# Reordering of the step schedule at the end of the first layer and of the weight loads on the sync queue

A Trainium2 kernel in raw Bass, reviewed for correctness before it was run.

## The reference

~~~python
import numpy as np
import jax
import jax.numpy as jnp
def _softmax(x, axis=-1):
    return jax.nn.softmax(x, axis=axis)
def _gelu(x):
    return jax.nn.gelu(x, approximate=True)
def _silu(x):
    return jax.nn.silu(x)
def _sigmoid(x):
    return jax.nn.sigmoid(x)
def _layernorm(x, axis=-1, eps=1e-05):
    m = jnp.mean(x, axis=axis, keepdims=True)
    v = jnp.var(x, axis=axis, keepdims=True)
    return (x - m) / jnp.sqrt(v + eps)
def _scatter_add(tgt, idx, src, axis=0):
    return tgt.at[idx].add(src)
def _segment_sum(src, seg, n):
    return jax.ops.segment_sum(src, seg, n)
kernel_name = 'mk_pixart_seq_d2_seqx_r4_8d52cf'
def setup_inputs(seed: int=0):
    np.random.seed(seed)
    _w = jnp.asarray
    def _rec_inputs():
        import jax
        import jax.numpy as jnp
        _rk = jax.random.key(seed)
        x = -0.0003929 + 0.9999 * jax.random.normal(jax.random.fold_in(_rk, 1), (2, 1024, 256), jnp.float32)
        _lenS = 1024 - jax.random.randint(jax.random.fold_in(_rk, 7), (2,), 0, max(1, 1024 // 4) + 1, jnp.int32)
        _lenS2 = 154 - jax.random.randint(jax.random.fold_in(_rk, 8), (2,), 0, max(1, 154 // 4) + 1, jnp.int32)
        _ctx_1024P = jax.random.normal(jax.random.fold_in(_rk, 11), (2, 16, 256), jnp.float32)
        _ctx_1024c = jax.random.dirichlet(jax.random.fold_in(_rk, 511), 0.3 * jnp.ones((16,), jnp.float32), (2, 154))
        _ctx_1024t = jnp.einsum('bsk,bkd->bsd', _ctx_1024c, _ctx_1024P)
        _ctx_1024t = _ctx_1024t * jax.lax.rsqrt(jnp.mean(jnp.square(_ctx_1024t)) + 1e-12) * 0.953939
        ctx_1024 = -1.39393e-06 + 0.999914 * (_ctx_1024t + 0.3 * jax.random.normal(jax.random.fold_in(_rk, 611), (2, 154, 256), jnp.float32))
        cond_1024 = -0.00920427 + 1.00102 * jax.random.normal(jax.random.fold_in(_rk, 12), (2, 256), jnp.float32)
        return (x, ctx_1024, cond_1024)
    x, ctx_1024, cond_1024 = _rec_inputs()
    def _L0_xcond_setup():
        import jax, jax.numpy as jnp
        import numpy as np
        EPS = 1e-05
        def _ada_ln(x, c, W_ss, b_ss):
            mu = jnp.mean(x, axis=-1, keepdims=True)
            var = jnp.mean((x - mu) ** 2, axis=-1, keepdims=True)
            h = (x - mu) / jnp.sqrt(var + EPS)
            ss = jax.nn.silu(c) @ W_ss + b_ss
            scale, bias = jnp.split(ss, 2, axis=-1)
            return (1.0 + scale)[:, None, :] * h + bias[:, None, :]
        key = jax.random.key(seed)
        ks = jax.random.split(key, 12)
        B, Lq, Lkv, H = (8, 512, 128, 256)
        s = 0.02
        return {'x_q': jax.random.normal(ks[0], (B, Lq, H), jnp.float32), 'x_kv': jax.random.normal(ks[1], (B, Lkv, H), jnp.float32), 't_vec': jax.random.normal(ks[2], (B, H), jnp.float32), 'Wq': jax.random.normal(ks[3], (H, H), jnp.float32) * s, 'bq': jnp.zeros((H,), jnp.float32), 'Wkv': jax.random.normal(ks[4], (H, 2 * H), jnp.float32) * s, 'bkv': jnp.zeros((2 * H,), jnp.float32), 'Wp': jax.random.normal(ks[5], (H, H), jnp.float32) * s, 'bp': jnp.zeros((H,), jnp.float32), 'Wss_q': jax.random.normal(ks[6], (H, 2 * H), jnp.float32) * s, 'bss_q': jnp.zeros((2 * H,), jnp.float32), 'Wss_kv': jax.random.normal(ks[7], (H, 2 * H), jnp.float32) * s, 'bss_kv': jnp.zeros((2 * H,), jnp.float32)}
    _L0_xcond_all = _L0_xcond_setup()
    _L0_xcond_in = {k: v for k, v in _L0_xcond_all.items() if k in ('Wq', 'bq', 'Wkv', 'bkv', 'Wp', 'bp', 'Wss_q', 'bss_q', 'Wss_kv', 'bss_kv')}
    del _L0_xcond_all
    def _L1_xcond_setup():
        import jax, jax.numpy as jnp
        import numpy as np
        H = 256
        RH = 2 * H
        E = 3
        B, T, P = (8, 512, 64)
        LN_EPS = 1e-05
        def _layer_norm(x, gamma, beta):
            mu = jnp.mean(x, axis=-1, keepdims=True)
            var = jnp.mean(jnp.square(x - mu), axis=-1, keepdims=True)
            return (x - mu) * jax.lax.rsqrt(var + LN_EPS) * gamma + beta
        key = jax.random.key(seed)
        ks = jax.random.split(key, 24)
        s = lambda fan_in: 1.0 / np.sqrt(fan_in)
        inp = {'mix_hidden_states': jax.random.normal(ks[0], (B, T, H), jnp.float32), 'global_anchor': jax.random.normal(ks[1], (B, H), jnp.float32), 'prototype_bank': jax.random.normal(ks[2], (B, P, H), jnp.float32), 'ln_gamma': jnp.ones((H,), jnp.float32), 'ln_beta': jnp.zeros((H,), jnp.float32), 'Wq': jax.random.normal(ks[3], (H, H), jnp.float32) * s(H), 'Wk': jax.random.normal(ks[4], (H, H), jnp.float32) * s(H), 'Wv': jax.random.normal(ks[5], (H, H), jnp.float32) * s(H), 'router_W': jax.random.normal(ks[6], (3 * H, E), jnp.float32) * s(3 * H), 'router_b': jnp.zeros((E,), jnp.float32), 'e_w1': jax.random.normal(ks[7], (E, 3 * H, RH), jnp.float32) * s(3 * H), 'e_b1': jnp.zeros((E, RH), jnp.float32), 'e_w2': jax.random.normal(ks[8], (E, RH, H), jnp.float32) * s(RH), 'e_b2': jnp.zeros((E, H), jnp.float32), 'gate_w1': jax.random.normal(ks[9], (3 * H, H), jnp.float32) * s(3 * H), 'gate_b1': jnp.zeros((H,), jnp.float32), 'gate_w2': jax.random.normal(ks[10], (H, H), jnp.float32) * s(H), 'gate_b2': jnp.zeros((H,), jnp.float32), 'out_w': jax.random.normal(ks[11], (H, H), jnp.float32) * s(H), 'out_b': jnp.zeros((H,), jnp.float32)}
        return inp
    _L1_xcond_all = _L1_xcond_setup()
    _L1_xcond_in = {k: v for k, v in _L1_xcond_all.items() if k in ('ln_gamma', 'ln_beta', 'Wq', 'Wk', 'Wv', 'router_W', 'router_b', 'e_w1', 'e_b1', 'e_w2', 'e_b2', 'gate_w1', 'gate_b1', 'gate_w2', 'gate_b2', 'out_w', 'out_b')}
    del _L1_xcond_all
    return {'x': x, 'ctx_1024': ctx_1024, 'cond_1024': cond_1024, 'L0_xcond_Wq': _L0_xcond_in['Wq'], 'L0_xcond_bq': _L0_xcond_in['bq'], 'L0_xcond_Wkv': _L0_xcond_in['Wkv'], 'L0_xcond_bkv': _L0_xcond_in['bkv'], 'L0_xcond_Wp': _L0_xcond_in['Wp'], 'L0_xcond_bp': _L0_xcond_in['bp'], 'L0_xcond_Wss_q': _L0_xcond_in['Wss_q'], 'L0_xcond_bss_q': _L0_xcond_in['bss_q'], 'L0_xcond_Wss_kv': _L0_xcond_in['Wss_kv'], 'L0_xcond_bss_kv': _L0_xcond_in['bss_kv'], 'L1_xcond_ln_gamma': _L1_xcond_in['ln_gamma'], 'L1_xcond_ln_beta': _L1_xcond_in['ln_beta'], 'L1_xcond_Wq': _L1_xcond_in['Wq'], 'L1_xcond_Wk': _L1_xcond_in['Wk'], 'L1_xcond_Wv': _L1_xcond_in['Wv'], 'L1_xcond_router_W': _L1_xcond_in['router_W'], 'L1_xcond_router_b': _L1_xcond_in['router_b'], 'L1_xcond_e_w1': _L1_xcond_in['e_w1'], 'L1_xcond_e_b1': _L1_xcond_in['e_b1'], 'L1_xcond_e_w2': _L1_xcond_in['e_w2'], 'L1_xcond_e_b2': _L1_xcond_in['e_b2'], 'L1_xcond_gate_w1': _L1_xcond_in['gate_w1'], 'L1_xcond_gate_b1': _L1_xcond_in['gate_b1'], 'L1_xcond_gate_w2': _L1_xcond_in['gate_w2'], 'L1_xcond_gate_b2': _L1_xcond_in['gate_b2'], 'L1_xcond_out_w': _L1_xcond_in['out_w'], 'L1_xcond_out_b': _L1_xcond_in['out_b']}
def reference(x, ctx_1024, cond_1024, L0_xcond_Wq, L0_xcond_bq, L0_xcond_Wkv, L0_xcond_bkv, L0_xcond_Wp, L0_xcond_bp, L0_xcond_Wss_q, L0_xcond_bss_q, L0_xcond_Wss_kv, L0_xcond_bss_kv, L1_xcond_ln_gamma, L1_xcond_ln_beta, L1_xcond_Wq, L1_xcond_Wk, L1_xcond_Wv, L1_xcond_router_W, L1_xcond_router_b, L1_xcond_e_w1, L1_xcond_e_b1, L1_xcond_e_w2, L1_xcond_e_b2, L1_xcond_gate_w1, L1_xcond_gate_b1, L1_xcond_gate_w2, L1_xcond_gate_b2, L1_xcond_out_w, L1_xcond_out_b):
    import jax
    import jax.numpy as jnp
    def _L0_xcond_ref(x_q, x_kv, t_vec, Wq, bq, Wkv, bkv, Wp, bp, Wss_q, bss_q, Wss_kv, bss_kv):
        import jax, jax.numpy as jnp
        import numpy as np
        EPS = 1e-05
        def _ada_ln(x, c, W_ss, b_ss):
            mu = jnp.mean(x, axis=-1, keepdims=True)
            var = jnp.mean((x - mu) ** 2, axis=-1, keepdims=True)
            h = (x - mu) / jnp.sqrt(var + EPS)
            ss = jax.nn.silu(c) @ W_ss + b_ss
            scale, bias = jnp.split(ss, 2, axis=-1)
            return (1.0 + scale)[:, None, :] * h + bias[:, None, :]
        B, Lq, H = x_q.shape
        Lkv = x_kv.shape[1]
        nh = 16
        dh = H // nh
        xq = _ada_ln(x_q, t_vec, Wss_q, bss_q)
        xkv = _ada_ln(x_kv, t_vec, Wss_kv, bss_kv)
        q = (xq @ Wq + bq).reshape(B, Lq, nh, dh)
        kv = (xkv @ Wkv + bkv).reshape(B, Lkv, 2, nh, dh)
        k = kv[:, :, 0]
        v = kv[:, :, 1]
        scores = jnp.einsum('bqhd,bkhd->bhqk', q, k) / jnp.sqrt(jnp.float32(dh))
        attn = jax.nn.softmax(scores, axis=-1)
        out = jnp.einsum('bhqk,bkhd->bqhd', attn, v).reshape(B, Lq, H)
        return x_q + (out @ Wp + bp)
    def _L1_xcond_ref(mix_hidden_states, global_anchor, prototype_bank, ln_gamma, ln_beta, Wq, Wk, Wv, router_W, router_b, e_w1, e_b1, e_w2, e_b2, gate_w1, gate_b1, gate_w2, gate_b2, out_w, out_b):
        import jax, jax.numpy as jnp
        import numpy as np
        H = 256
        RH = 2 * H
        E = 3
        B, T, P = (8, 512, 64)
        LN_EPS = 1e-05
        def _layer_norm(x, gamma, beta):
            mu = jnp.mean(x, axis=-1, keepdims=True)
            var = jnp.mean(jnp.square(x - mu), axis=-1, keepdims=True)
            return (x - mu) * jax.lax.rsqrt(var + LN_EPS) * gamma + beta
        x = mix_hidden_states
        nx = _layer_norm(x, ln_gamma, ln_beta)
        q = nx @ Wq
        k = prototype_bank @ Wk
        v = prototype_bank @ Wv
        scores = jnp.einsum('bth,bph->btp', q, k) * H ** (-0.5)
        weights = jax.nn.softmax(scores, axis=-1)
        evidence = jnp.einsum('btp,bph->bth', weights, v)
        anchor = jnp.broadcast_to(global_anchor[:, None, :], nx.shape)
        combined = jnp.concatenate([nx, evidence, anchor], axis=-1)
        router_logits = combined @ router_W + router_b
        router_probs = jax.nn.softmax(router_logits, axis=-1)
        h = jax.nn.silu(jnp.einsum('btc,ecr->bter', combined, e_w1) + e_b1)
        expert_out = jnp.einsum('bter,erh->bteh', h, e_w2) + e_b2
        routed = jnp.sum(expert_out * router_probs[..., None], axis=-2)
        g = jax.nn.sigmoid(jax.nn.silu(combined @ gate_w1 + gate_b1) @ gate_w2 + gate_b2)
        refined_delta = g * (routed @ out_w + out_b)
        return x + refined_delta
    x = _L0_xcond_ref(x, ctx_1024, cond_1024, L0_xcond_Wq, L0_xcond_bq, L0_xcond_Wkv, L0_xcond_bkv, L0_xcond_Wp, L0_xcond_bp, L0_xcond_Wss_q, L0_xcond_bss_q, L0_xcond_Wss_kv, L0_xcond_bss_kv)
    x = _L1_xcond_ref(x, cond_1024, ctx_1024, L1_xcond_ln_gamma, L1_xcond_ln_beta, L1_xcond_Wq, L1_xcond_Wk, L1_xcond_Wv, L1_xcond_router_W, L1_xcond_router_b, L1_xcond_e_w1, L1_xcond_e_b1, L1_xcond_e_w2, L1_xcond_e_b2, L1_xcond_gate_w1, L1_xcond_gate_b1, L1_xcond_gate_w2, L1_xcond_gate_b2, L1_xcond_out_w, L1_xcond_out_b)
    return x
_drawn_inputs = setup_inputs
def setup_inputs(seed=0):
    import zlib
    import numpy as np
    out = dict(_drawn_inputs(seed))
    spreads = {'L0_xcond_bq': (0.0, 2.0),
     'L0_xcond_bkv': (0.0, 0.1),
     'L0_xcond_bp': (0.0, 0.1),
     'L0_xcond_bss_q': (0.0, 2.0),
     'L0_xcond_bss_kv': (0.0, 0.65),
     'L1_xcond_ln_gamma': (1.0, 0.588),
     'L1_xcond_ln_beta': (0.0, 0.607),
     'L1_xcond_router_b': (0.0, 0.413),
     'L1_xcond_e_b1': (0.0, 0.419),
     'L1_xcond_e_b2': (0.0, 0.1),
     'L1_xcond_gate_b1': (0.0, 0.8),
     'L1_xcond_gate_b2': (0.0, 0.8),
     'L1_xcond_out_b': (0.0, 0.1)}
    factors = {'L0_xcond_Wq': 8.0, 'L0_xcond_Wss_q': 8.0}
    for name, (base, spread) in spreads.items():
        noise = np.random.default_rng([zlib.crc32(name.encode()), seed]).standard_normal(out[name].shape)
        drawn = base * np.exp(spread * noise) if base else spread * noise
        out[name] = jnp.asarray(drawn.astype(out[name].dtype))
    for name, factor in factors.items():
        out[name] = (out[name] * factor).astype(out[name].dtype)
    return out
~~~

## The kernel before

This version deadlocked:

~~~text
DeadlockException: Deadlock detected!
simulate(): machine quiescent with 8 timeline(s) still parked — deadlock:
  core 0 I-1586: parked on SemWait { wait: SyncWait { sync_type: semaphore, id: 182, ant_name: Some("m_hi"), wait_mode: sem_ge_imm, wait_value: Some(1), wait_reg: None }, receive_overhead_ns: 7 }
  core 0 I-1588: parked on DeviceAcquire { device: Engine { engine: DVE, component: WAIT_STAGE }, role: OTHER, parts: DeviceParts { mask: 65535, mode: 0 } }
  core 0 I-1590: parked on DeviceAcquire { device: Engine { engine: DVE, component: WAIT_STAGE }, role: OTHER, parts: DeviceParts { mask: 65535, mode: 0 } }
  core 0 I-200: parked on SemWait { wait: SyncWait { sync_type: semaphore, id: 205, ant_name: Some("y_used"), wait_mode: sem_ge_imm, wait_value: Some(9), wait_reg: None }, receive_overhead_ns: 8 }
  core 0 I-3557: parked on SemWait { wait: SyncWait { sync_type: semaphore, id: 114, ant_name: Some("ld_w1e"), wait_mode: sem_ge_imm, wait_value: Some(16), wait_reg: None }, receive_overhead_ns: 12 }
  core 0 I-579: parked on SemWait { wait: SyncWait { sync_type: semaphore, id: 181, ant_name: Some("m_mm"), wait_mode: sem_ge_imm, wait_value: Some(1), wait_reg: None }, receive_overhead_ns: 8 }
  core 0 I-581: parked on DeviceAcquire { device: Engine { engine: Activation, component: WAIT_STAGE }, role: OTHER, parts: DeviceParts { mask: 65535, mode: 0 } }
[cut]
~~~

Parts that the change does not touch are left out, as marked.

~~~python
from contextlib import ExitStack
import numpy as np
import concourse.bass as bass
from concourse import mybir
F32 = mybir.dt.float32
F32R = mybir.dt.float32r
I32 = mybir.dt.int32
ALU = mybir.AluOpType
ACT = mybir.ActivationFunctionType
AXX = mybir.AxisListType.X
P = 128
B, LQ, D = 2, 1024, 256
LK = 154
NH, DH = 16, 16
KC = D // P
CT = 512
NC = B * LQ // CT
CPB = NC // B
TJ = CT // P
GH = 4
NG = NH // GH
NU = NG + 1
GR = NC * NG
KP = 160
KT = LK - P
E, RH = 3, 512
HB = E * RH // P
GB = D // P
M1 = HB + GB
W1N = M1 * P
SC1 = LK + E
EPS = 1e-5
TAIL3 = 96
SM = {}
_at = 0
for _n, _w in (("cond", KC * B), ("bss", 8), ("bq", NG), ("bk", NG), ("gamma", KC), ("beta", KC),
               ("b1", M1), ("rb", E), ("m0", 1), ("m1", 1), ("m16", 1), ("m26", 1), ("rwn", KC * E),
               ("rwa", KC * E), ("rwe", KC * E), ("eb2", KC * E)):
    SM[_n] = (_at, _at + _w)
    _at += _w
SMW = _at
SHAPES = {
    "x": (P, B * LQ // P, D), "small": (P, SMW), "ident": (P, P), "ctx": (P, 3, D),
    "ctxT": (P, KC, B, KP), "wss": (P, KC, 8, P), "wq": (P, KC, NG, P), "wk": (P, KC, NG, P),
    "wv": (P, KC, D), "bv": (P, D), "wp": (P, KC, D), "bp": (P, D),
    "pwqT": (P, KC, D), "pwk": (P, KC, D), "pwv": (P, KC, D),
    "w1n": (P, KC, W1N), "w1e": (P, KC, W1N), "w1a": (P, KC, W1N),
    "ew2T": (P, KC, E * RH), "outw": (P, KC, D),
    "outb": (P, D), "gw2": (P, KC, D), "gb2": (P, D),
}
def build(nc, dram, out):
    ctx = ExitStack()
    with ctx:
        def sem(name):
            return ctx.enter_context(nc.semaphore(name))
        def sb(name, shape, dt=F32, where=ctx):
            return where.enter_context(nc.sbuf_tensor(name, list(shape), dt))
        pair = ctx.enter_context(nc.psum_tensor("pair", [P, 2, 512], F32))
        bank = [ctx.enter_context(nc.psum_tensor(f"bank{i}", [P, 512], F32)) for i in range(6)]
        B_S, B_P, B_ST, B_U, B_TOK = [pair[:, i, :] for i in range(2)], bank[0:2], bank[2:4], bank[4], bank[5]
        B_Y, B_G, B_SC, B_H, B_F = B_S, bank[0], bank[1], bank[2:4], bank[4:6]
        K_BANK = [B_ST[0], B_ST[1], B_P[0], B_P[1]]
        V_BANK = [B_U, B_TOK, B_S[0], B_S[1]]
        M_BANK = [B_TOK] * 4 + [B_H[0], B_H[1], B_U, B_G] * 2
        x = sb("x_sb", (P, NC * TJ, D))
        small = sb("small_sb", (P, SMW))
        ident = sb("ident_sb", (P, P))
        negI = sb("negI", (P, P), F32R)
        w1h = sb("w1h", (P, KC, W1N), F32R)
        w1l = sb("w1l", (P, KC, W1N), F32R)
        pre0 = ExitStack()
        ctxt = sb("ctx_sb", (P, 3, D), F32, pre0)
        vtf = sb("vtf", (P, D), F32, pre0)
        bv = sb("bv_sb", (P, D), F32, pre0)
        xkv = sb("xkv", (P, KC, B, KP), F32, pre0)
        pre0.close()
        w2 = sb("w2", (P, HB, D))
        b2 = sb("b2", (P, E, D))
        ab1 = sb("ab1", (P, M1, B))
        kq = sb("kq", (P, KC, B, SC1))
        vf = sb("vf", (P, KC, B, KP))
        vt = sb("vt", (P, KC, B, 32))
        mr = sb("mr", (P, B, E, LK))
        cr = sb("cr", (P, B, E))
        stage = [sb("stage0", (P, KC, 512)), sb("stage1", (P, KC, 256))]
        st6 = sb("st6", (P, TJ + 3, 6))
        mv = sb("mv", (P, TJ + 3, 2))
        rs = sb("rs", (P, 3, TJ + 3))
        def sm(name, i=0, n=1):
            return small[:, SM[name][0] + i:SM[name][0] + i + n]
        ops = ExitStack()
        ctxT = sb("ctxT_sb", (P, KC, B, KP), F32, ops)
        pw = sb("pw", (P, 3, KC, D), F32, ops)
        pk = sb("pk", (P, KC, B, KP), F32, ops)
        outb = sb("outb_sb", (P, D), F32, ops)
        ops.close()
        w1_ = ExitStack()
        w1e = sb("w1e_sb", (P, KC, W1N), F32, w1_)
        w1_.close()
        late = ExitStack()
        acc = sb("acc", (P, TJ, D), F32, late)
        gz = sb("gz", (P, 2, D), F32, late)
        th = sb("th", (P, TJ, D), F32, late)
        late.close()
        sb("place", (P, KC, W1N))
        l0 = ExitStack()
        KAW, KBW = GH * LK + P, GH * P + P
        keys_ = sb("keys", (P, B, NG, KAW + KBW), F32R, l0)
        ka, kb = keys_[:, :, :, 0:KAW], keys_[:, :, :, KAW:KAW + KBW]
        bp = sb("bp_sb", (P, D), F32, l0)
        wp = sb("wp_sb", (P, KC, D), F32, l0)
        wqh = sb("wqh", (P, KC, NG, P), F32R, l0)
        wql = sb("wql", (P, KC, NG, P), F32R, l0)
        ssc = sb("ssc", (P, 8, B), F32, l0)
        vmain = sb("vmain", (P, B, NH, 32), F32, l0)
        vtail = sb("vtail", (P, B, NG, P), F32, l0)
        lnt = sb("lnt", (P, 2, D), F32, l0)
        xh = sb("xh", (P, KC, CT), F32R, l0)
        xl = sb("xl", (P, KC, CT), F32R, l0)
        xf = sb("xf", (P, KC, CT), F32, l0)
        nm = sb("nm", (P, 2, TJ, P), F32R, l0)
        rz = sb("rz", (P, NH), F32, l0)
        pre = ExitStack()
        wss = sb("wss_sb", (P, KC, 8, P), F32, pre)
        wk = sb("wk_sb", (P, KC, NG, P), F32, pre)
        wv = sb("wv_sb", (P, KC, D), F32, pre)
        wq = sb("wq_sb", (P, KC, NG, P), F32, pre)
        xkv4 = sb("xkv4", (P, KC, B, GH, 32), F32, pre)
        kh = sb("kh", (P, NG, B, KP), F32R, pre)
        kg = sb("kg", (P, NG, B, LK), F32R, pre)
        pre.close()
        qh = sb("qh", (P, 2, CT), F32R, l0)
        ql = sb("ql", (P, 2, CT), F32R, l0)
        z = sb("z", (P, 2, D), F32, l0)
        zt = sb("zt", (P, 2, KC, P), F32, l0)
        pt = sb("pt", (P, GH + 1, CT), F32, l0)
        u = sb("u", (P, NU, CT), F32, l0)
        csilu = sb("csilu", (P, KC, B), F32, l0)
        outw = sb("outw_sb", (P, KC, D), F32, l0)
        l0.close()
        l1 = ExitStack()
        m_ = sb("m_ev", (P, B, 3, W1N), F32R, l1)
        mh, ml, mt = m_[:, :, 0, :], m_[:, :, 1, :], m_[0:TAIL3, :, 2, :]
        gw2 = sb("gw2_sb", (P, KC, D), F32, l1)
        gb2 = sb("gb2_sb", (P, D), F32, l1)
        hg = sb("hg", (P, GB, CT), F32, l1)
        lnt1 = sb("lnt1", (P, 2, D), F32, l1)
        wh = sb("wh", (P, 2, CT), F32R, l1)
        wl = sb("wl", (P, 2, CT), F32R, l1)
        wt = sb("wt", (TAIL3, 2, CT), F32R, l1)
        pe_ = sb("pe_", (P, 2, LK), F32, l1)
        nxf = sb("nxf", (P, KC, CT), F32, l1)
        nx0 = sb("nx0", (P, 2, KC, CT), F32R, l1)
        pn = sb("pn", (P, 2, P), F32, l1)
        pn3 = sb("pn3", (P, 2, 3, 32), F32, l1)
        ttr = sb("ttr", (P, LK), F32, l1)
        nmx = sb("nmx", (P, 2), F32, l1)
        sme = sb("sme", (P, 2), F32, l1)
        rec = sb("rec", (P, 2), F32, l1)
        lg = sb("lg", (P, TJ, E), F32, l1)
        lw = sb("lw", (P, TJ, E), F32, l1)
        lx = sb("lx", (P, TJ), F32, l1)
        le = sb("le", (P, TJ, E), F32, l1)
        pr = sb("pr", (P, 2, TJ, E), F32, l1)
        nx1 = sb("nx1", (P, 2, KC, CT), F32R, l1)
        nx = (nx0, nx1)
        hid = sb("hid", (P, 2, 4, CT), F32, l1)
        l1.close()
        ld = {n: sem(f"ld_{n}") for n in SHAPES if n not in ("x", "w1n", "w1a", "ew2T")}
        ld_x = [sem(f"ld_x{c}") for c in range(NC)]
        NW1 = W1N // 256
        PE_PIECES = [("w1a", i) for i in range(4)] + [("ew2T", i) for i in range(3)]
        ld_a, ld_b = [sem(f"ld_piece{i}") for i in range(7)], [sem(f"ld_w1n{i}") for i in range(NW1)]
        stored = sem("stored")
        silu_d, ss_mm, ss_r = sem("silu_done"), sem("ss_mm"), sem("ss_ready")
        zeroed, neg_r, wq_r = sem("zeroed"), sem("neg_ready"), sem("wq_split")
        cl_r, cl_t, xkv_r, x4_r, ones_r = sem("ctx_ln"), sem("ctx_t"), sem("xkv_ready"), sem("xkv4_ready"), sem("ones_ready")
        k_mm, kh_r, kg_r, v_mm, v_r, ka_r, kb_r = sem("k_mm"), sem("kh_ready"), sem("kg_ready"), sem("v_mm"), sem("v_ready"), sem("ka_ready"), sem("kb_ready")
        prep_mm, prep_r, w1_r = sem("prep_mm"), sem("prep_ready"), sem("w1_split")
        ln_r, ln_t, xf_r, xh_r, xl_r = sem("ln_ready"), sem("ln_taken"), sem("xf_ready"), sem("xh_ready"), sem("xl_ready")
        pj_d, qh_r, ql_r = sem("proj_done"), sem("qh_ready"), sem("ql_ready")
        s1_d, mx_d, nm_d = sem("rowscores_done"), sem("max_done"), sem("shift_added")
        st_d, ex_d, av_d, u_r = sem("keyscores_done"), sem("exp_done"), sem("av_done"), sem("u_ready")
        uz_d, z_r, zt_d, zt_r = sem("uz_done"), sem("z_ready"), sem("zt_done"), sem("zt_ready")
        wp_d, xb_r, x1_r = sem("wp_done"), sem("xb_ready"), sem("x1_ready")
        m_mm, m_h, m_l = sem("m_mm"), sem("m_hi"), sem("m_lo")
        l_r, l_t, nf_r, nh_r, nl_r = sem("l_ready"), sem("l_taken"), sem("nxf_ready"), sem("nxh_ready"), sem("nxl_ready")
        sc_d, nm1_r, e1_d, pn_r, w_t = sem("sc_done"), sem("nmx_ready"), sem("e1_done"), sem("pn_ready"), sem("w_taken")
        wh_r, w_r, lg_r, le_r, pr_r = sem("wh_ready"), sem("w_ready"), sem("lg_ready"), sem("le_ready"), sem("pr_ready")
        h_mm, h_r, g_mm, gz_r, th_r = sem("h_mm"), sem("h_ready"), sem("g_mm"), sem("gz_ready"), sem("th_ready")
        y_mm, y_r, o_r = sem("y_mm"), sem("y_used"), sem("out_ready")
        dch, pch = sem("vector_chain"), sem("pool_chain")
        OPS = [("pk", 0), ("pk", 1), ("kq", 0), ("kq", 1), ("v", 0), ("v", 1), ("mr", 0), ("mr", 1), ("b2", 0), ("b2", 1), ("cr",)]
        PREP = OPS + [("anchor", i) for i in range(4)] + [("w2", i, hf) for i in range(3) for hf in range(2)]
        PI = {t: n for n, t in enumerate(PREP)}
        def tile_steps(n):
            return ("uz", n), ("zt", n), ("wp", n)
        def l0_steps():
            yield ("proj", 0)
            for q in range(TJ):
                yield ("rows", 0, q)
            yield ("proj", 1)
            yield ("shift", 0)
            prep = 0
            for g in range(GR):
                c, gi = divmod(g, NG)
                n, m = g + 1, g + 2
                fill = [()] * 6
                first = list(front1(0))
                if c > 0 and gi < 2:
                    fill = [(s,) for t in (0, 1) for s in tile_steps(TJ * (c - 1) + 2 * gi + t)]
                if c + 1 < NC:
                    if gi < 2:
                        fill[3] += (("stats", c + 1, gi),)
                    if gi == 1:
                        fill[5] += (("norm", c + 1, 0),)
                    elif gi == 2:
                        fill[0] += (("xt", c + 1, 0), ("norm", c + 1, 1))
                        fill[1] += (("xt", c + 1, 1), ("split", c + 1, 0))
                        fill[2] += (("split", c + 1, 1),)
                if c >= CPB and gi >= 2:
                    fill[3] += (("m", 2 * (c - CPB) + gi - 2),)
                if g == GR - 2:
                    fill[0] += tuple(first[0])
                    fill[3] += tuple(first[1])
                    fill[5] += tuple(first[2])
                elif g == GR - 1:
                    fill[0] += tuple(first[3])
                    fill[1] += tuple(first[4])
                    fill[3] += tuple(first[5])
                    fill[5] += tuple(first[6])
                for i in ((1, 3, 5) if c == 0 else (3, 5) if gi >= 2 else ()):
                    if prep < len(PREP):
                        fill[i] += (("prep", prep),)
                        prep += 1
                yield ("keys", g, 0)
                if n < GR:
                    yield ("rows", n, 0)
                yield ("keys", g, 1)
                yield from fill[0]
                yield ("keys", g, 2)
                if n < GR:
                    yield ("rows", n, 1)
                yield from fill[1]
                yield ("keys", g, 3)
                yield ("keys", g, 4)
                yield from fill[2]
                if n < GR:
                    yield ("rows", n, 2)
                yield from fill[3]
                if n < GR:
                    yield ("rows", n, 3)
                yield from fill[4]
                if m < GR:
                    yield ("proj", m)
                if n < GR:
                    yield ("shift", n)
                yield ("av", g)
                yield from fill[5]
            assert prep == len(PREP)
        MP = [(b, i) for b in range(B) for i in range(4)] + [(None, i) for i in range(4)]
        NM0 = 4
        def m_hi(n):
            return n + 1 if n < 4 * B else 4 * B + 3 * (n + 1 - 4 * B)
        def front1(c):
            n = TJ * c
            yield (("ln_stats", c),)
            yield (("ln", c, 0),)
            yield (("nxt", c, 0), ("ln", c, 1))
            yield (("nxt", c, 1),)
            yield (("nxf", c),)
            if c:
                yield ()
            yield (("score", n),)
            for j in range(TJ + 1):
                group = ()
                if j > 0:
                    group += (("wtr", n + j - 1),)
                if j < TJ:
                    group += (("weights", n + j),)
                if j + 1 < TJ:
                    group += (("score", n + j + 1),)
                yield group
            yield (("router", c),)
        def between_steps():
            first = iter(list(front1(0))[7:])
            tail = [s for j in range(TJ) for s in tile_steps(TJ * (NC - 1) + j)]
            for n in range(len(tail)):
                yield tail[n]
                if n < len(MP) - NM0:
                    yield ("m", NM0 + n)
                yield from next(first, ())
        def l1_steps():
            for c in range(NC):
                take = front1(c + 1) if c + 1 < NC else iter(())
                experts = iter([("expert", c, e, j) for e in (0, 1) for j in range(TJ)])
                for i, m in enumerate(HORD):
                    yield ("hidden", c, m)
                    if 2 <= i < 6:
                        yield ("gate", TJ * c + i - 2)
                    if i < 4:
                        if c:
                            yield ("expert", c - 1, 2, i)
                    elif i >= 6:
                        yield next(experts)
                    yield from next(take, ())
            for j in range(TJ):
                yield ("expert", NC - 1, 2, j)
        def feat(c):
            return [B_F[0][:, :], B_F[1][:, :]] if c else B_S
        HORD = [HB, HB + 1] + list(range(HB))
        def hid_buf(c, m):
            return hg[:, m - HB, :] if m >= HB else hid[:, (E * c + m // 4) % 2, m % 4, :]
        def walk(steps, parts):
            for s in steps:
                if s[0] in parts:
                    parts[s[0]](*s[1:])
        block = ctx.enter_context(nc.Block())
        @block.sync
        def _(sp):
            def load(dst, name):
                sp.dma_start(dst, dram[name]).then_inc(ld[name], 16)
            load(wss[:], "wss")
            load(small[:], "small")
            load(wk[:], "wk")
            load(wv[:], "wv")
            load(bv[:], "bv")
            load(wp[:], "wp")
            for c in range(1, NC):
                sp.dma_start(x[:, TJ * c:TJ * c + TJ, :], dram["x"][:, TJ * c:TJ * c + TJ, :]).then_inc(ld_x[c], 16)
            for n, (name, i) in enumerate(PE_PIECES):
                if n:
                    pname, pi = PE_PIECES[n - 1]
                    sp.wait_ge(prep_mm, 1 + PI[("anchor", pi) if pname == "w1a" else ("w2", pi, 1)])
                w = min(512, SHAPES[name][2] - 512 * i)
                sp.dma_start(stage[0][:, :, 0:w], dram[name][:, :, 512 * i:512 * i + w]).then_inc(ld_a[n], 16)
            sp.wait_ge(prep_r, len(OPS))
            load(w1e[:], "w1e")
            sp.wait_ge(x1_r, TJ * NC)
            load(gw2[:], "gw2")
            load(gb2[:], "gb2")
            for c in range(NC):
                sp.wait_ge(o_r, TJ * c + TJ)
                sp.dma_start(out[:, TJ * c:TJ * c + TJ, :], x[:, TJ * c:TJ * c + TJ, :]).then_inc(stored, 16)
            sp.wait_ge(stored, 16 * NC)
        @block.gpsimd
        def _(pool):
            count = [0]
            def link(ins):
                count[0] += 1
                ins.then_inc(pch, 1)
                pool.wait_ge(pch, count[0])
            g_ = nc.gpsimd
            g_.memset(keys_[:].bitcast(F32), 0.0).then_inc(zeroed, 1)
            g_.memset(nm[:].bitcast(F32), 0.0).then_inc(zeroed, 1)
            link(g_.memset(vmain[:], 0.0))
            g_.memset(vmain[:, :, :, DH:DH + 1], 1.0).then_inc(zeroed, 1)
            g_.memset(vtail[:], 0.0).then_inc(zeroed, 1)
            pool.wait_ge(zeroed, 4)
            pool.wait_ge(ld["small"], 16)
            pool.wait_ge(kh_r, NG)
            for j in range(GH):
                r = slice(32 * j, 32 * j + 32)
                for dst, o, w in ((P * j, 0, P), (P * GH + 32 * j, P, KT)):
                    g_.tensor_scalar(kb[r, :, :, dst:dst + w].rearrange("p b g n -> p g b n"), kh[r, :, :, o:o + w],
                                     small[r, SM["m0"][0]:SM["m0"][1]], small[r, SM["m16"][0]:SM["m16"][1]],
                                     ALU.mult, ALU.add).then_inc(kb_r, 1)
                    pool.wait_ge(kb_r, 2 * j + (1 if w == P else 2))
            for j in range(GH):
                r = slice(32 * j, 32 * j + 32)
                link(g_.tensor_copy(vtail[r, :, :, 32 * j + DH:32 * j + DH + 1].rearrange("p b g o -> p (b g) o"),
                                    small[r, SM["m26"][0]:SM["m26"][1]].unsqueeze(1).broadcast_to([32, B * NG, 1])))
            g_.tensor_copy(kq[:, :, :, LK:SC1], sm("rwn", 0, KC * E).rearrange("p (k e) -> p k e", k=KC)
                           .unsqueeze(2).broadcast_to([P, KC, B, E])).then_inc(ones_r, 1)
            pool.wait_ge(ones_r, 1)
            def xb(c, half):
                if (c, half) == (0, 0):
                    pool.wait_ge(ld["bp"], 16)
                for j in (2 * half, 2 * half + 1):
                    n = TJ * c + j
                    pool.wait_ge(ln_r, n + 1)
                    g_.tensor_tensor(x[:, n, :], x[:, n, :], bp[:], ALU.add).then_inc(xb_r, 1)
            def piece(i):
                o = slice(256 * i, 256 * i + 256)
                pool.wait_ge(ld_b[i], 16)
                g_.tensor_copy(w1h[:, :, o], stage[1][:]).then_inc(w1_r, 1)
                pool.wait_ge(w1_r, 2 * i + 1)
                g_.tensor_tensor(w1l[:, :, o], stage[1][:], w1h[:, :, o], ALU.subtract).then_inc(w1_r, 1)
                if i + 1 < NW1:
                    pool.wait_ge(w1_r, 2 * i + 2)
                    pool.dma_start(stage[1][:], dram["w1n"][:, :, 256 * (i + 1):256 * (i + 2)]).then_inc(ld_b[i + 1], 16)
            def av(g):
                if g < NW1:
                    piece(g)
            pool.dma_start(stage[1][:], dram["w1n"][:, :, 0:256]).then_inc(ld_b[0], 16)
            xb(0, 0)
            xb(0, 1)
            walk(l0_steps(), {"xt": xb, "av": av})
            def expert(c, e, j):
                if e < E - 1:
                    return
                n = TJ * c + j
                pool.wait_ge(y_r, TJ * (E * c + e) + j + 1)
                pool.wait_ge(th_r, n + 1)
                link(g_.tensor_scalar(th[:, j, :], th[:, j, :], 1.0, None, ALU.add))
                link(g_.tensor_tensor(acc[:, j, :], th[:, j, :], acc[:, j, :], ALU.mult))
                g_.tensor_tensor(x[:, n, :], x[:, n, :], acc[:, j, :], ALU.add).then_inc(o_r, 1)
            walk(l1_steps(), {"expert": expert})
        @block.scalar
        def _(act):
            def load(dst, name):
                act.dma_start(dst, dram[name]).then_inc(ld[name], 16)
            load(ctxt[:], "ctx")
            act.dma_start(x[:, 0:TJ, :], dram["x"][:, 0:TJ, :]).then_inc(ld_x[0], 16)
            load(ident[:], "ident")
            load(wq[:], "wq")
            load(bp[:], "bp")
            load(ctxT[:], "ctxT")
            load(pw[:, 0], "pwqT")
            load(pw[:, 1], "pwk")
            load(pw[:, 2], "pwv")
            load(outw[:], "outw")
            load(outb[:], "outb")
            A = nc.scalar.activation
            act.wait_ge(ld["small"], 16)
            A(csilu[:], small[:, 0:KC * B].rearrange("p (k b) -> p k b", k=KC), ACT.Silu).then_inc(silu_d, 1)
            act.wait_ge(ss_r, 1)
            act.wait_ge(cl_t, 1)
            for k in range(KC):
                for b in range(B):
                    for dst, o, w in ((0, P * b, P), (P, B * P + 32 * b, 32)):
                        A(xkv[:, k, b, dst:dst + w], B_S[k][:, o:o + w], ACT.Identity, bias=ssc[:, 6 + k, b:b + 1],
                          scale=ssc[:, 4 + k, b:b + 1]).then_inc(xkv_r, 1)
            def xt(c, half):
                b = c // CPB
                act.wait_ge(ln_t, 2 * c + half + 1)
                if c:
                    act.wait_ge(xl_r, 2 * (c - 1) + half + 1)
                o = 2 * P * half
                for k in range(KC):
                    A(xf[:, k, o:o + 2 * P], B_TOK[:, 2 * P * k:2 * P * k + 2 * P], ACT.Identity, bias=ssc[:, 2 + k, b:b + 1],
                      scale=ssc[:, k, b:b + 1]).then_inc(xf_r, 1)
            xt(0, 0)
            xt(0, 1)
            for gi in range(NG):
                act.wait_ge(k_mm, gi + 1)
                A(kh[:, gi], K_BANK[gi][:, 0:B * KP].rearrange("p (b n) -> p b n", b=B), ACT.Identity,
                  bias=sm("bk", gi)).then_inc(kh_r, 1)
            act.wait_ge(ld["wq"], 16)
            A(wqh[:], wq[:], ACT.Copy).then_inc(wq_r, 1)
            def proj(g):
                act.wait_ge(pj_d, g + 1)
                if g >= 2:
                    act.wait_ge(st_d, (GH + 1) * (g - 1))
                A(qh[:, g % 2, :], B_P[g % 2][:, :], ACT.Identity, bias=sm("bq", g % NG)).then_inc(qh_r, 1)
            def keys(g, k):
                n = (GH + 1) * g + k
                act.wait_ge(st_d, n + 1)
                if k == 0 and g:
                    act.wait_ge(av_d, g)
                if n == 0:
                    act.wait_ge(v_r, 2 * B)
                A(pt[:, k, :], B_ST[n % 2][:, :], ACT.Exp, scale=DH ** -0.5).then_inc(ex_d, 1)
            def av(g):
                c = g // NG
                act.wait_ge(av_d, g + 1)
                if g >= NU:
                    act.wait_ge(uz_d, TJ * ((g - NU) // NG + 1))
                A(u[:, g % NU, :], B_U[:, :], ACT.Copy).then_inc(u_r, 1)
            def ztr(n):
                act.wait_ge(zt_d, n + 1)
                if n >= 2:
                    act.wait_ge(wp_d, n - 1)
                A(zt[:, n % 2, :, :], B_TOK[:, 0:D].rearrange("p (k n) -> p k n", k=KC), ACT.Copy).then_inc(zt_r, 1)
            def mpiece(n):
                b, i = MP[n]
                w = min(512, W1N - 512 * i)
                act.wait_ge(m_mm, n + 1)
                src = M_BANK[n]
                o = slice(512 * i, 512 * i + w)
                if b is None:
                    A(mt[0:32, 0, o], src[0:32, 0:w], ACT.Copy).then_inc(m_h, 1)
                    A(mt[32:64, 1, o], src[32:64, 0:w], ACT.Copy).then_inc(m_h, 1)
                    A(mt[0:32, 1, o], src[32:64, 0:w], ACT.Copy).then_inc(m_h, 1)
                else:
                    A(mh[:, b, o], src[:, 0:w], ACT.Copy).then_inc(m_h, 1)
            def nxf_(c):
                act.wait_ge(l_t, TJ * (c + 1))
                if c:
                    act.wait_ge(sc_d, TJ * c)
                for k in range(KC):
                    if c:
                        act.wait_ge(nl_r, KC * (c - 1) + k + 1)
                    A(nxf[:, k, :], feat(c)[k], ACT.Identity, bias=sm("beta", k), scale=sm("gamma", k)).then_inc(nf_r, 1)
            def score(n):
                act.wait_ge(nm1_r, n + 1)
                if n >= 2:
                    act.wait_ge(lg_r, n - 1)
                A(pe_[:, n % 2, :], B_SC[:, 0:LK], ACT.Exp, bias=nmx[:, n % 2:n % 2 + 1],
                  accum_out=sme[:, n % 2:n % 2 + 1]).then_inc(e1_d, 1)
            def router(c):
                act.wait_ge(w_t, TJ * (c + 1))
                if c == 0:
                    act.wait_ge(av_d, GR)
                if c >= 2:
                    act.wait_ge(h_mm, M1 * (c - 1))
                A(wh[:, c % 2, :], feat(c)[0][:, :], ACT.Copy).then_inc(wh_r, 1)
                A(wt[:, c % 2, :], feat(c)[1][0:TAIL3, :], ACT.Copy).then_inc(wh_r, 1)
                act.wait_ge(le_r, 2 * c + 1)
                A(le[:], lg[:], ACT.Exp).then_inc(le_r, 1)
            def hidden(c, m):
                n = M1 * c + HORD.index(m)
                act.wait_ge(h_mm, n + 1)
                q = E * c + m // 4
                if m >= HB:
                    if c:
                        act.wait_ge(g_mm, TJ * c)
                elif q >= 2:
                    act.wait_ge(y_mm, TJ * (q - 1))
                A(hid_buf(c, m), B_H[n % 2][:, :], ACT.Silu, bias=ab1[:, m, c // CPB:c // CPB + 1]).then_inc(h_r, 1)
            def gate(n):
                act.wait_ge(gz_r, n + 1)
                if n >= TJ:
                    act.wait_ge(o_r, n - TJ + 1)
                A(th[:, n % TJ, :], gz[:, n % 2, :], ACT.Tanh, scale=0.5).then_inc(th_r, 1)
            first = {"m": mpiece, "nxf": nxf_, "score": score, "router": router}
            walk(l0_steps(), {"xt": xt, "proj": proj, "keys": keys, "av": av, "zt": ztr, **first})
            walk(between_steps(), {"zt": ztr, **first})
            walk(l1_steps(), {"nxf": nxf_, "score": score, "router": router, "hidden": hidden, "gate": gate})
        @block.vector
        def _(dve):
            V = nc.vector
            count = [0]
            def link(ins):
                count[0] += 1
                ins.then_inc(dch, 1)
                dve.wait_ge(dch, count[0])
            def stats(tiles):
# ... lines 539 to 662 left out
            def prep(n):
# ... lines 664 to 690 left out
                else:
                    ins = V.tensor_tensor(cr[:], src[:, 0:B * E].rearrange("p (b e) -> p b e", b=B),
                                          sm("rb", 0, E).unsqueeze(1).broadcast_to([P, B, E]), ALU.add)
                ins.then_inc(prep_r, 1)
            def mpiece(n):
                b, i = MP[n]
# ... lines 697 to 794 left out
        def _(pe):
            mm = nc.tensor.matmul
            def same(column):
                return column.broadcast_to([P, P])
            def passes(dst, terms, first=True, last=True, free=False):
                for i, (a, b_) in enumerate(terms):
                    ins = mm(dst, a, b_, start=first and i == 0, stop=last and i == len(terms) - 1,
                             skip_group_check=free)
                return ins
# ... lines 804 to 928 left out
            def prep(n):
                t = PREP[n]
                if n:
                    pe.wait_ge(prep_r, n)
                take_tok(prep_r, n + 1)
                st, bk_ = stage[0], B_TOK
                if t[0] == "anchor":
# ... lines 936 to 969 left out
            def mpiece(n):
                b, i = MP[n]
                w = min(512, W1N - 512 * i)
                if n == 0:
                    pe.wait_ge(ld["w1e"], 16)
                    pe.wait_ge(prep_r, len(OPS))
                if n < NM0:
                    take_tok(m_l, n + 1)
# ... lines 978 to 985 left out
                passes(src[0:rows_, 0:w],
                       [((vt[:, k].rearrange("p b n -> p (b n)") if b is None else vf[:, k, b, 0:P]),
                         w1e[:, k, 512 * i:512 * i + w]) for k in range(KC)]).then_inc(m_mm, 1)
            def nxt(c, half):
                if c and half == 0:
# ... lines 991 to 1000 left out
            def score(n):
                c, j = divmod(n, TJ)
                pe.wait_ge(nf_r, KC * (c + 1))
                if n == 0:
                    pe.wait_ge(prep_r, PI[("cr",)] + 1)
                    pe.wait_ge(ql_r, GR)
                if n:
# ... lines 1008 to 1015 left out
            def hidden(c, m):
# ... lines 1017 to 1020 left out
                if m == HB:
                    pe.wait_ge(nl_r, KC * (c + 1))
                    pe.wait_ge(w_r, 2 * (c + 1))
                    pe.wait_ge(m_l, len(MP))
                if n >= 2:
                    pe.wait_ge(h_r, n - 1)
# ... lines 1027 to 1055 left out
def laid_out(v):
# ... lines 1057 to 1091 left out
    a["pwqT"], a["pwk"], a["pwv"] = chunks(f("L1_xcond_Wq").T), chunks(f("L1_xcond_Wk")), chunks(f("L1_xcond_Wv"))
    a["w1n"], a["w1e"], a["w1a"] = chunks(w1[0:D]), chunks(w1[D:2 * D]), chunks(w1[2 * D:])
    a["ew2T"] = chunks(f("L1_xcond_e_w2").reshape(E * RH, D).T)
    a["outw"], a["outb"] = chunks(f("L1_xcond_out_w")), rep(f("L1_xcond_out_b"))
    a["gw2"], a["gb2"] = chunks(f("L1_xcond_gate_w2")), rep(f("L1_xcond_gate_b2"))
    return {n: np.ascontiguousarray(a[n].reshape(s)) for n, s in SHAPES.items()}
def kernel(**inputs):
# ... lines 1099 to 1102 left out
    dram = {n: nc.dram_tensor(f"in_{n}", s, F32, kind="ExternalInput").ap() for n, s in SHAPES.items()}
    out = nc.dram_tensor("out_x", SHAPES["x"], F32, kind="ExternalOutput").ap()
# ... lines 1105 to 1108 left out
~~~

## The change

The version sets out to remove the deadlock by bringing the evidence weights `w1e` on chip early enough for the `m` pieces that run inside the first layer. The sync engine now loads `w1e` right after the first staged piece, as soon as the eleven `OPS` preparations have released the memory under it. The opening of the second layer's first chunk (statistics, normalisation, transposes, features, first score) is respread over the last two groups. Its normalisation now begins after the last row scores and the last shift.

~~~diff
--- before.py
+++ after.py
@@ -220,15 +220,13 @@
                         fill[2] += (("split", c + 1, 1),)
                 if c >= CPB and gi >= 2:
                     fill[3] += (("m", 2 * (c - CPB) + gi - 2),)
                 if g == GR - 2:
-                    fill[0] += tuple(first[0])
-                    fill[3] += tuple(first[1])
-                    fill[5] += tuple(first[2])
+                    fill[3] += tuple(first[0])
+                    fill[5] += tuple(first[1])
                 elif g == GR - 1:
-                    fill[0] += tuple(first[3])
-                    fill[1] += tuple(first[4])
-                    fill[3] += tuple(first[5])
+                    for i in range(4):
+                        fill[i] += tuple(first[2 + i])
                     fill[5] += tuple(first[6])
                 for i in ((1, 3, 5) if c == 0 else (3, 5) if gi >= 2 else ()):
                     if prep < len(PREP):
                         fill[i] += (("prep", prep),)
@@ -328,15 +326,16 @@
             load(wp[:], "wp")
             for c in range(1, NC):
                 sp.dma_start(x[:, TJ * c:TJ * c + TJ, :], dram["x"][:, TJ * c:TJ * c + TJ, :]).then_inc(ld_x[c], 16)
             for n, (name, i) in enumerate(PE_PIECES):
+                if n == 1:
+                    sp.wait_ge(prep_r, len(OPS))
+                    load(w1e[:], "w1e")
                 if n:
                     pname, pi = PE_PIECES[n - 1]
                     sp.wait_ge(prep_mm, 1 + PI[("anchor", pi) if pname == "w1a" else ("w2", pi, 1)])
                 w = min(512, SHAPES[name][2] - 512 * i)
                 sp.dma_start(stage[0][:, :, 0:w], dram[name][:, :, 512 * i:512 * i + w]).then_inc(ld_a[n], 16)
-            sp.wait_ge(prep_r, len(OPS))
-            load(w1e[:], "w1e")
             sp.wait_ge(x1_r, TJ * NC)
             load(gw2[:], "gw2")
             load(gb2[:], "gb2")
             for c in range(NC):
~~~

## The check

The check is the build for the chip, then a run in the instruction-level simulator with its race detector on. The run must end, and the outputs must be finite and agree with the reference within bounds. The ways it can end:

A. it passes
B. a data race: two accesses to the same memory (SBUF, PSUM or DRAM) that nothing orders, a PSUM bank conflict among them
C. a semaphore race: a wait that different increments can meet, or an increment or clear that is not ordered with a wait and can change what the wait sees
D. deadlock or hang: instructions wait on each other for ever, whether the build finds the cycle, the simulator stops, or the run times out
E. NaN or inf turns up in an output or on the way
F. wrong values: finite, but they differ from the reference by more than the check allows
G. a read of memory that was never written or still holds another tile's data, or an access out of bounds
H. the build refuses the kernel: no space, an operand or instruction that the hardware rules do not allow, or a check of the builder such as low-precision accumulation
I. the chip stops the program with an error

## The review, before the run

**The old cycle.** `m` step 0 sits in `fill[3]` of g=10 (c=2, gi=2), and PE waits there on `ld["w1e"]`. SP used to issue `w1e` after all seven pieces. Piece 6 needs `prep_mm` ≥ 1+PI[("w2",1,1)] = 19. The preps are spread as 12 in c=0, 4 in c=1, 4 in c=2 and 1 in c=3, so prep 16 stands behind `m` 0 in the same fill. That closed the loop.

**The new order on SP.** Piece 0 is issued, then `sp.wait_ge(prep_r, len(OPS))` needs 11. Preps 0 to 10 all run in c=0, and none of them uses a staged piece. After `w1e`, piece 1 waits for `prep_mm` ≥ 12. That is prep 11 (anchor 0, `fill[5]` of g=3), and it needs only piece 0. Each later piece waits on the prep that used the piece before it. No wait on SP depends on `m`, so the cycle is gone.

**Memory under `w1e`.** It overlays `ctxT`, `pw`, `pk` and `outb`: 3584 floats against 3072, with `place` reserving the range. `prep_r` ≥ 11 means every `OPS` result has been evacuated. PE takes the preps one at a time (`pe.wait_ge(prep_r, n)`). Going by their names and sources, the anchor and `w2` preps use `small`, `stage[0]` and `outw`, none of which is in that range. Safe, with the prep bodies unseen.

**`m` over the keys.** `m_` for b=0 covers floats 0 to 5376, and `keys_` for b=0 covers 0 to 5536. Pieces 0 to 3 write only b=0, from g=10 on. PE last reads those keys in group 7, and ACT writes only after `m_mm`. The b=1 half is written in `between_steps`, after `keys(15)`. Safe.

**Coverage of the split.** `first[0]` and `first[1]` go to g=14. `first[2]` to `first[5]` go to fills 0 to 3 of g=15, and `first[6]` to `fill[5]`. `between_steps` resumes at `[7:]`. Nothing is dropped or doubled.

**Wait chain in g=15.**
- `nxt(0,0)` uses `ln(0,0)` from g=14; `ln(0,1)` follows in the same fill.
- `nxt(0,1)` is in `fill[1]`, and `nxf(0)` with `l_t` ≥ 4 is in `fill[2]`.
- `score(0)` with `nf_r` ≥ 2 is in `fill[3]`, behind `m` 3 on PE, ACT and DVE alike.

Every producer comes earlier in the common walk. No first-layer step visibly waits on these, so moving them later cannot close a loop.

**Second-layer buffers over first-layer ones.** `lnt1` (12544–13056) lies on `wqh`/`wql`, last read by `proj(15)` in g=13. `ln(0,0)` now follows `shift(15)` in the DVE walk, where the shifted projection must already exist. `nxf` lies on `lnt` and `xh`; ACT has already waited `pj_d` ≥ 16 for `qh`. `pn`, `nmx` and `sme` lie on `nm`, and `score(0)` waits `ql_r` ≥ GR. `wh` and `wt` reach `vmain` and `vtail`, covered by `act.wait_ge(av_d, GR)`. Safe.

**PSUM.** `feat(0)` is `B_S`. The last row scores there are `rows(15,3)` in g=14, and DVE takes their maximum before `ln(0,0)` in its walk, so `l_r` should carry that order to `nxt`. `B_SC` is `B_P[1]`, freed by `ql_r`. `B_TOK` passes from `m` to prep through `take_tok(m_l, n + 1)`, and DVE reads it after ACT through `m_h`.

**Counts.** `m_l` needs 12 for 12 pieces. `m_hi` gives 8+3 per tail piece, which matches the three ACT copies. `assert prep == len(PREP)` holds at 21.

**Numerics, dtypes, shapes.** Unchanged by the edit.

**Least trusted place.** The code behind `m` 0 (first-chunk work inside the first layer, `between_steps`, the second layer) was not reached in the deadlocked run, and much of its DVE and PE side is not shown. A missing wait on a shared bank or overlaid buffer would first appear there.

Chances: A 66%, B 12%, C 3%, D 9%, E 1%, F 4%, G 3%, H 1%, I 1%.

Forecast: A

## The result

The version passed the check.

## Why

**What the earlier run fixes.** The deadlock report shows three waits that belong to step `("m", 0)`: `ld_w1e` at 16, `m_mm` at 1 and `m_hi` at 1. In code these are `pe.wait_ge(ld["w1e"], 16)`, ACT's `act.wait_ge(m_mm, n + 1)` with n = 0, and a wait for the first `m_h` increment, which ACT makes after `m_mm`. The wait for `y_used` at 9 is Pool's `TJ * (E * c + e) + j + 1` for c=0, e=2, j=0. Pool had therefore left the first layer and is no link in the loop.

**Why it stopped.** On PE, `("m", 0)` comes first in `fill[3]` of g=10. Prep 16 is appended behind it, because c=0 has taken 12 preps and c=1 four. On SP, the old text reached piece 5, with its wait for prep 16 (`prep_mm` ≥ 17), before `load(w1e[:], "w1e")`. PE thus waited for a load later on SP, and SP for a prep later on PE. SP's own parked entry is not printed, so its place is counted from the code.

**Why the new place holds.** Of the staged pieces, SP now issues only piece 0 before `w1e`, and it then waits for `prep_r` ≥ 11. Preps 0 to 10 run in c=0, at least seven groups before `m` 0. Prep 11, in `fill[5]` of g=3, uses piece 0, which SP has already issued. No later SP wait stands before the load that `m` 0 needs.

The room is not tight. With `if n == 5`, SP would have passed only `prep_mm` ≥ 15 (prep 14, in g=7). With `if n == 6`, it would first need prep 16 and the old loop would return. Neither was run.

**Memory under `w1e`.** `w1e` (3584 floats) lies over `ctxT`, `pw`, `pk` and `outb` (3072). `sp.wait_ge(prep_r, len(OPS))` is the visible line that orders the load after their readers. Without it nothing visible would keep the DMA from overwriting operands still in use. That was not run.

**The respread steps.** `front1(0)` has 12 entries. `first[0]` and `first[1]` go to g=14, `first[2]` to `first[5]` go to fills 0 to 3 of g=15, `first[6]` goes to `fill[5]`, and `between_steps` takes `[7:]`. The `+=` keeps `m` 3 in `fill[3]`. With `range(3)`, `score(0)` would vanish from every engine's walk, and the `nm1_r`, `e1_d` and `sc_d` counts behind it would fall short.

**Overlays.** `lnt1` covers parts of `wqh` and `wql`, last used by `proj(15)` in g=13. `ln(0, 0)` now comes after `shift(15)`. `nxf` covers most of `xh`, and ACT has passed `act.wait_ge(pj_d, g + 1)` for g=15 by then. `wh` and `wt` reach `vmain` and `vtail`, guarded by `act.wait_ge(av_d, GR)`. `m_` for b=0 covers floats 0 to 5376 of the range whose first 5536 hold the keys of b=0, last read in g=7.

**What stays open.** The two edits were run only together. The old loop stands at g=10, so moving steps in g=14 and g=15 cannot have removed it; moving the load accounts for that. Whether the respread was needed at all is not shown, since the earlier run never got that far. Several DVE and PE bodies are left out above; for them the clean run is the only evidence.

## On a chip

The pass covers the simulator's timing and its activation functions. The Trainium skill's page on ScalarE activation LUTs says `Exp` on trn2 comes from piecewise cubics generated to an error budget of 400 ULP; nothing shown says whether the simulator reproduces that error, so agreement with the reference on a chip is open.

## The review in hindsight

The forecast was right. The deciding step was to walk SP's waits against the prep schedule: "No wait on SP depends on `m`, so the cycle is gone." It counted the preps per chunk (12, 4, 4, 1), put prep 16 behind `m` 0, and found that piece 1 needs only prep 11.

Two points are loose. The quoted sentence is too wide: the wait before piece 5 still needs prep 16, which stands behind `m` 0 on PE. What holds is that no SP wait before the `w1e` load depends on `m`. The other point is that the review shows the old loop through piece 6 and `prep_mm` ≥ 19. That wait did stand before the old load, but SP would have been held a piece earlier: piece 5 waits for `prep_mm` ≥ 17, which is prep 16 itself. The conclusion does not change, but the earlier holder also shows how far the load could be moved back before the loop returns.

The 12% for a data race had a fair ground. The work behind `m` 0 was not reached in the deadlocked run, and part of the code that orders it is left out above.

## What to carry to other kernels

When several engines walk one shared list of steps and another queue feeds them with loads, check that queue's order separately. List every wait before a load and ask whether the step that satisfies it stands behind the step that needs the load. When a load is moved forward into memory that overlays earlier buffers, find the wait that covers the last access, read or write, to each of them. After a deadlock is removed, treat all code behind the old stopping point as never exercised.
